# A change to a kernel

A Trainium2 kernel in raw Bass. Each change is traced through the code before it is run; then its result is given, and at the end why.

## The inputs

From the reference program:

~~~python
kernel_name = 'mk_adaln_d1_jaxref_r4_8b40f5'
~~~

The reference program's inputs, by name, type and shape:

~~~text
L0_attn_x: float32 [4, 1024, 256]
L0_attn_Wq: float32 [256, 256]
L0_attn_bq: float32 [256]
L0_attn_Wk: float32 [256, 256]
L0_attn_bk: float32 [256]
L0_attn_Wv: float32 [256, 256]
L0_attn_bv: float32 [256]
L0_ffn_gate_w: float32 [256, 8]
L0_ffn_dense_1_w: float32 [8, 1024, 256]
L0_ffn_dense_1_b: float32 [8, 1024]
L0_ffn_dense_2_w: float32 [8, 256, 512]
L0_ffn_dense_2_b: float32 [8, 256]
L0_c: float32 [4, 256]
L0_wmod: float32 [256, 1536]
~~~

## The kernel

This version passes the check below. Parts that the changes do not touch are left out, as marked.

~~~python
import math
from contextlib import ExitStack
import numpy as np
import concourse.bass as bass
from concourse import mybir
ALU = mybir.AluOpType
ACT = mybir.ActivationFunctionType
F32 = mybir.dt.float32
BF16 = mybir.dt.bfloat16
FP16 = mybir.dt.float16
I32 = mybir.dt.int32
U32 = mybir.dt.uint32
AX_X = mybir.AxisListType.X
P = 128
BATCH, SEQ, D = 4, 1024, 256
TOKENS = BATCH * SEQ
KD = D // P
# ... lines 18 to 20 left out
BLK = 512
NBLK = TOKENS // BLK
TPB = BLK // P
TILES = TOKENS // P
PAIRS = TOKENS * TOP_K
PCOLS = PAIRS // P
SUB = 2
# ... lines 28 to 31 left out
OUT_ROWS = TOKENS + SUB * P
EPS_UNIT, EPS_LN = 1e-8, 1e-5
ALPHA, LIMIT = 1.702, 9.0
KEY, VAL, QRY = 0, 1, 2
SX, SW, SH = 8.0, 64.0, 16.0
SUP = SX * SW
# ... lines 38 to 41 left out
HI, LO = 0, 1
SPLIT = ((HI, HI), (LO, HI), (HI, LO))
WCH = 1024
RE, IM = 0, 1
def psum_plan():
    items = []
    for t in range(-1, NBLK + 2):
        if t + 1 < NBLK:
            items += [("z", t + 1, i) for i in range(6)] + [("ny", t + 1, 0)]
        if 0 <= t < NBLK:
            items.append(("pre", t, 0))
        if t >= 2:
            items.append(("gate", t - 2, 0))
        if 0 <= t < NBLK:
            items.append(("row", t, 0))
    return {item: n for n, item in enumerate(items)}, items
def adaln_moe_kernel(nc, x, wqkv, bqkv, gate_w, w1, b1, w2, b2, c_t, wmod, dft, idft, ident, tri, iota, out):
    place, order = psum_plan()
    ROT = 4
    h_scratch = nc.dram_tensor("h_scratch", (TOKENS, ROW), I32).ap()
    mod_tab = nc.dram_tensor("mod_tab", (BATCH, 4, D), I32).ap()
    x_blk = x.rearrange("(t j p) d -> t p j d", p=P, j=TPB)
    out_blk = out[0:TOKENS, :].rearrange("(t j p) d -> t p j d", p=P, j=TPB)
    hs_blk = h_scratch[:, 0:D].rearrange("(t j p) d -> t p j d", p=P, j=TPB)
    hs_gb = h_scratch[:, D:2 * D].rearrange("(b j p) d -> b p j d", p=P, b=BATCH)
    hs_pw = h_scratch[:, 2 * D:ROW].rearrange("(t p) d -> p t d", p=P)
    with ExitStack() as ctx:
        def sb(name, shape, dt=F32):
            return ctx.enter_context(nc.sbuf_tensor(name, shape, dt))
        def sem(name):
            return ctx.enter_context(nc.semaphore(name))
        def sems(name, n):
            return [sem(f"{name}{i}") for i in range(n)]
        w1_sb = sb("w1_sb", [P, 2, EXPERTS * KD * 2 * HID], FP16)
# ... lines 76 to 83 stand in the diff
            cursor[0] += n
            assert cursor[0] <= REGION, cursor
            return region[:, cursor[0] - n:cursor[0]]
        XS = 4
        x_sb = carve(XS * TPB * D).rearrange("p (s j d) -> p s j d", s=XS, j=TPB)
        n_sb = carve(TPB * D).rearrange("p (j d) -> p j d", j=TPB)
        h_t = carve(KD * BLK).rearrange("p (k n) -> p k n", k=KD)
        z_flat = carve(2 * 6 * BLK)
        z = z_flat.rearrange("p (s c r n) -> p s c r n", s=2, c=3, r=2)
        sq = carve(6 * BLK).rearrange("p (c r n) -> p c r n", c=3, r=2)
        m_flat = carve(2 * 3 * BLK)
        mag = m_flat.rearrange("p (s c n) -> p s c n", s=2, c=3)
        den = carve(BLK)
        rec = carve(BLK)
        uk = carve(2 * BLK).rearrange("p (r n) -> p r n", r=2)
        p_flat = carve(4 * BLK)
        prod = p_flat.rearrange("p (a r n) -> p a r n", a=2, r=2)
        s_flat = carve(4 * BLK)
        s_run = s_flat.rearrange("p (s r n) -> p s r n", s=2, r=2)
        x2 = carve(TPB * D).rearrange("p (j d) -> p j d", j=TPB)
        h2_parts = carve(TPB * D).bitcast(FP16).rearrange("p (j a d) -> p j a d", j=TPB, a=2)
        h2_rows = h2_parts.rearrange("p j a d -> p (j a d)").bitcast(I32).rearrange("p (j d) -> p j d", j=TPB)
        mod_bc = carve(BATCH * 3 * D).rearrange("p (b m d) -> p b m d", b=BATCH, m=3)
# ... lines 107 to 110 left out
        gate_h = carve(KD * EXPERTS).bitcast(FP16).rearrange("p (a k e) -> p a k e", a=2, k=KD)
        tri_sb = carve(2 * P).rearrange("p (a n) -> p a n", a=2)
        bias_f = carve(9)
        sca_t = carve(4 * BATCH).rearrange("p (w k b) -> p w k b", w=2, k=KD)
# ... lines 115 to 181 left out
        ps = ctx.enter_context(nc.psum_tensor("ps", [P, 8, 512], F32))
        TP, OUT, ROT0 = 0, 2, 4
        def rot(item):
            return ps[:, ROT0 + place[item] % ROT, :]
        c_in, sca_in, wmod_in, wraw_in, bq_in, ident_in, const_in, bias_in, mod_out, mod_in = (sem(n) for n in (
            "c_in sca_in wmod_in wraw_in bq_in ident_in const_in bias_in mod_out mod_in").split())
        x_in = sems("x_in", XS)
        x2_out, h2_out = sem("x2_out"), sem("h2_out")
        (sig_done, silu_done, sca_mm, sca_copied, sca_ready, pe_setup, act_setup, mod_mm, mod_copied, mod_ready, ga_ready,
         ln1_stats, ln1_agg, ln1_var, ln1_std, ln1_rstd, n_ready, tp_done, ht_ready, z_mm, z_ready, sq_ready,
         mag_ready, root_ready, eps_ready, den_ready, all_ready, rec_ready, rkv_ready, rq_ready, uk_ready,
         prod_ready, scan_ready, uq_ready, x1_ready, g_ready, nymm, ny_read, ny_absd, ny_rec, ny_unitd, ny_kvd,
         pre_mm, tot_read, ny_sum, ny_done, row_mm, row_ready, idft_done, x2_ready, ln2_stats,
         ln2_agg, ln2_var, ln2_std, ln2_rstd, h2_mid, h2_ready, tp2_done, h2t_ready, gate_mm, gate_ready) = (
            sem(n) for n in (
                "sig_done silu_done sca_mm sca_copied sca_ready pe_setup act_setup mod_mm mod_copied mod_ready ga_ready "
                "ln1_stats ln1_agg ln1_var ln1_std ln1_rstd n_ready tp_done ht_ready z_mm z_ready sq_ready "
                "mag_ready root_ready eps_ready den_ready all_ready rec_ready rkv_ready rq_ready uk_ready "
                "prod_ready scan_ready uq_ready x1_ready g_ready nymm ny_read ny_absd ny_rec ny_unitd ny_kvd "
                "pre_mm tot_read ny_sum ny_done row_mm row_ready idft_done x2_ready ln2_stats "
                "ln2_agg ln2_var ln2_std ln2_rstd h2_mid h2_ready tp2_done h2t_ready gate_mm gate_ready").split())
# ... lines 203 to 212 stand in the diff
            "pw_set pw_ready gb_out pw_out spare_out").split())
        (up_g, up_v, gs_ready, gs_clip, v_ready, h_ready, hid_ready, down_done,
         y_ready, b1_ready) = (sem(n) for n in (
            "up_g up_v gs_ready gs_clip v_ready h_ready hid_ready down_done "
            "y_ready b1_ready").split())
        block = ctx.enter_context(nc.Block())
        def bank_free(e, item):
            n = place[item] - ROT
            if n >= 0:
                kind, t, i = order[n]
                s, v = {"z": (z_ready, 6 * t + i + 1), "ny": (ny_read, t + 1), "pre": (ny_sum, 2 * t + 2),
                        "gate": (gate_ready, t + 1), "row": (row_ready, t + 1)}[kind]
                e.wait_ge(s, v)
        W1_CHUNKS = EXPERTS * KD * 2 * HID // WCH
# ... lines 227 to 240 stand in the diff
            return [w2_sb[:, a, (n - W1_CHUNKS) * WCH:(n - W1_CHUNKS + 1) * WCH] for a in (HI, LO)]
        @block.sync
        def _(sp):
            sp.dma_start(wraw, wqkv).then_inc(wraw_in, 16)
            sp.dma_start(wmod_sb[:, :, 0:2 * D], wmod[:, :, 0:2 * D]).then_inc(sca_in, 16)
            sp.dma_start(x_sb[:, 0], x_blk[0]).then_inc(x_in[0], 16)
# ... lines 247 to 265 stand in the diff
                    load_weights(sp, n)
                sp.wait_ge(h2_lo, t + 1)
                sp.dma_start(hs_blk[t], h2_rows).then_inc(h2_out, 16)
            sp.wait_ge(gate_ready, NBLK)
            sp.wait_ge(x2_out, 16 * NBLK)
            sp.wait_ge(h2_out, 16 * NBLK)
            sp.wait_ge(tp2_done, KD * NBLK)
            sp.wait_ge(idft_done, NBLK)
            sp.dma_start(iota_all, iota).then_inc(iota_in, 16)
            for e in range(EXPERTS):
                if 2 * NBLK + 2 + e < W_CHUNKS:
                    load_weights(sp, 2 * NBLK + 2 + e)
            sp.dma_start(b1_t.rearrange("p e a q -> p (e a q)"), b1).then_inc(bias_in, 16)
            sp.dma_start(b2_bc, b2.partition_broadcast(P)).then_inc(bias_in, 16)
            sp.wait_ge(pw_ready, 1)
            sp.dma_start(hs_pw, pw_row.rearrange("p t a -> p (t a)").bitcast(I32).rearrange("p (t a) -> p t a", a=4)
                         ).then_inc(pw_out, 16)
            sp.wait_ge(gb_out, 16 * BATCH)
            sp.wait_ge(spare_out, 16)
            sp.wait_ge(pw_out, 16)
            for t in range(MOE_TILES):
                sp.wait_ge(gathered[t % XG], 16 * SUB * (t // XG + 1))
                if t >= 2:
                    sp.wait_ge(up_v, 2 * (t - 1))
                for u in range(SUB):
                    sp.dma_start_transpose(xg_t[:, t % 2, :, u * P:(u + 1) * P], xg[:, t % XG, u, 0:2 * D]
                                           ).then_inc(xgt[t % 2], 16)
            for i in range(2):
                sp.wait_ge(scattered[i], 16 * SUB * ((MOE_TILES + 1 - i) // 2))
        @block.tensor
        def _(pe):
            def transform_weights():
                pe.wait_ge(wraw_in, 32)
                for c in range(3):
                    for kd in range(KD):
                        for ke in range(KD):
# ... lines 302 to 307 stand in the diff
                        lhs = dft_sb[:, ke, r * P:(r + 1) * P] if r < 2 else alt_rep
                        mm = pe.matmul(ps[:, 6, 3 * r:3 * r + 3], lhs, bq_sb[:, ke, :],
                                       start=(ke == 0), stop=(ke == KD - 1))
                mm.then_inc(pe_setup, 1)
            def scale_columns():
                pe.wait_ge(sca_in, 16)
                pe.wait_ge(silu_done, 1)
                for w in range(2):
                    for kd in range(KD):
                        for ke in range(KD):
                            at = w * D + kd * P
                            mm = pe.matmul(ps[:, 7, (w * KD + kd) * BATCH:(w * KD + kd + 1) * BATCH],
                                           wmod_sb[:, ke, at:at + P], c_silu[:, ke, :],
                                           start=(ke == 0), stop=(ke == KD - 1))
                mm.then_inc(sca_mm, 1)
            def modulation_rows():
                pe.wait_ge(wmod_in, 16)
                for half in range(2):
                    for ke in range(KD):
                        mm = pe.matmul(ps[0:BATCH, OUT + half, :], c_silu[:, ke, :],
# ... lines 328 to 330 left out
            def transpose_rows(src, t, done):
                for k in range(KD):
                    for j in range(TPB):
                        mm = pe.transpose(ps[:, TP + k, j * P:(j + 1) * P], src[:, j, k * P:(k + 1) * P],
                                          ident_sb[:])
                    mm.then_inc(done, 1)
            def project(t):
                pe.wait_ge(n_ready, TPB * (t + 1))
                if t == 0:
                    pe.wait_ge(ident_in, 16)
                    pe.wait_ge(act_setup, 7)
# ... lines 342 to 347 stand in the diff
                pe.wait_ge(ht_ready, KD * (t + 1))
                for i in range(6):
                    c, r = i // 2, i % 2
                    bank_free(pe, ("z", t, i))
                    for k in range(KD):
                        mm = pe.matmul(rot(("z", t, i)), w_spec[:, c, k, r * P:(r + 1) * P], h_t[:, k, :],
                                       start=(k == 0), stop=(k == KD - 1))
                    mm.then_inc(z_mm, 1)
                bank_free(pe, ("ny", t, 0))
                for j in range(TPB):
                    for k in range(KD):
                        mm = pe.matmul(rot(("ny", t, 0))[:, 3 * j:3 * j + 3], h_t[:, k, j * P:(j + 1) * P],
                                       w_spec[:, :, k, 2 * P], start=(k == 0), stop=(k == KD - 1))
                mm.then_inc(nymm, 1)
            def nyquist_sums(t):
# ... lines 363 to 365 left out
                bank_free(pe, ("pre", t, 0))
                pe.matmul(rot(("pre", t, 0))[:, 0:TPB], tri_sb[:, 0, :], ny_kv, start=True, stop=True)
                pe.matmul(rot(("pre", t, 0))[:, TPB:2 * TPB], tri_sb[:, 1, :], ny_kv, start=True,
                          stop=True).then_inc(pre_mm, 1)
# ... lines 370 to 375 stand in the diff
                        for j in range(TPB):
                            mm = pe.transpose(bank[:, a * BLK + j * P:a * BLK + (j + 1) * P],
                                              h2_parts[:, j, a, k * P:(k + 1) * P], ident_h[:])
                    mm.then_inc(tp2_done, 1)
            def gate(t):
                pe.wait_ge(h2t_ready, KD * (t + 1))
                bank_free(pe, ("gate", t, 0))
                for j in range(TPB):
                    n = 0
                    for k in range(KD):
                        cols = h_t[:, k, :].bitcast(FP16)
                        for xa, wa in SPLIT:
                            mm = pe.matmul(rot(("gate", t, 0))[:, j * EXPERTS:(j + 1) * EXPERTS],
                                           cols[:, xa * BLK + j * P:xa * BLK + (j + 1) * P], gate_h[:, wa, k, :],
# ... lines 390 to 395 stand in the diff
                for j in range(TPB):
                    mm = pe.transpose(rot(("row", t, 0))[0:1, j * P:(j + 1) * P], ny_g[:, j:j + 1], ident_sb[:])
                mm.then_inc(row_mm, 1)
            def inverse(t):
                pe.wait_ge(row_ready, t + 1)
# ... lines 401 to 406 left out
                for j in range(TPB):
                    for r in range(2):
                        mm = pe.matmul(ps[:, OUT + j // 2, (j % 2) * D:(j % 2 + 1) * D],
# ... lines 410 to 416 stand in the diff
                    project(t + 1)
                if t == -1:
                    modulation_rows()
                if t >= 2:
                    gate_rows(t - 2)
                if 0 <= t < NBLK:
# ... lines 423 to 428 stand in the diff
            pe.wait_ge(cast_done, 1)
            pe.matmul(ps[:, 0, :], tri_b[:, 0, :], onehot_b, start=True, stop=True)
            pe.matmul(ps[:, 1, :], tri_b[:, 1, :], onehot_b, start=True, stop=True).then_inc(rank_mm, 1)
            for c in range(PCOLS):
                g = c // GRP % 2
                pe.wait_ge(hi_made, c + 1)
                pe.matmul(ps[:, 2, 0:SLOT_COLS], lo_hot[:, g, c % GRP, :], hi_hot[:, g, c % GRP, :],
                          start=(c == 0), stop=(c == PCOLS - 1)).then_inc(perm_mm, 1)
            YB, GV = 2, 4
            def up(t, s, e, rows):
                pe.wait_ge(xgt[s], 16 * SUB * rows)
                for half in range(2):
                    for a, freed, done in ((0, gs_ready, up_g), (1, v_ready, up_v)):
                        if not isinstance(t, int) or t >= 1:
                            pe.wait_ge(freed, 2 * t + half - 1)
                        for f in (2 * half, 2 * half + 1):
                            n = 0
                            for k in range(KD):
                                for wa in (HI, LO):
                                    w = w1_sb[:, wa, bass.ds(e * (KD * 2 * HID) + (k * 2 + a) * HID + f * P, P)]
                                    for xa in (HI, LO)[:2 - wa]:
                                        mm = pe.matmul(ps[:, GV + 2 * half + a, (f % 2) * MT:(f % 2 + 1) * MT], w,
# ... lines 451 to 454 left out
            def down(t, s, e):
# ... lines 456 to 458 left out
                for u in range(SUB):
                    n = 0
                    for k in range(KF):
                        for wa in (HI, LO):
                            w = w2_sb[:, wa, bass.ds(e * (KF * D) + k * D, D)]
                            for xa in (HI, LO)[:2 - wa]:
                                mm = pe.matmul(ps[:, YB + s, u * D:(u + 1) * D], hid[:, s, xa, k, u * P:(u + 1) * P], w,
# ... lines 466 to 471 left out
            def six_turns(n):
                e = experts(n)
                for m in range(XG):
                    t = XG * n + m
                    up(t + 1, (m + 1) % 2, e[m + 1], 3 * n + (m + 1) // 2 + 1)
# ... lines 477 to 483 stand in the diff
            six_turns(0)
            with pe.Fori(1, SIX) as n:
                six_turns(n)
# ... lines 487 to 494 left out
        def _(act):
            nc.scalar.dma_start(c_sb, c_t).then_inc(c_in, 16)
            nc.scalar.dma_start(dft_sb, dft[:, :, 0:NF]).then_inc(wraw_in, 16)
            nc.scalar.dma_start(ident_sb[:], ident).then_inc(ident_in, 16)
            nc.scalar.dma_start(alt_rep, tri[:, 3, :]).then_inc(bq_in, 16)
            nc.scalar.dma_start(bq_sb, bqkv).then_inc(bq_in, 16)
            nc.scalar.dma_start(idft_sb, idft).then_inc(const_in, 16)
            nc.scalar.dma_start(gate_sb, gate_w).then_inc(const_in, 16)
            nc.scalar.dma_start(tri_sb, tri[:, 0:2, :]).then_inc(const_in, 16)
# ... lines 504 to 517 stand in the diff
                for half in range(2):
                    act.wait_ge(mod_mm, half + 1)
                    nc.scalar.activation(mod_rows[:, 2 * half:2 * half + 2, :],
                                         ps[0:BATCH, OUT + half, :].rearrange("b (m d) -> b m d", m=2),
                                         ACT.Copy).then_inc(mod_copied, 1)
# ... lines 523 to 525 left out
            def spectra(t):
# ... lines 527 to 529 left out
                for k in range(KD):
# ... lines 531 to 535 left out
                    nc.scalar.activation(h_t[:, k, :], ps[:, TP + k, :], ACT.Identity,
                                         bias=sca_t[:, 0, k, b:b + 1],
                                         scale=sca_t[:, 1, k, b:b + 1]).then_inc(ht_ready, 1)
            def evacuate(t):
# ... lines 540 to 544 left out
                for i in range(6):
                    c, r = i // 2, i % 2
                    act.wait_ge(z_mm, 6 * t + i + 1)
                    nc.scalar.activation(z[:, t % 2, c, r, :], rot(("z", t, i)), ACT.Identity,
# ... lines 549 to 558 left out
            def roots(t):
                act.wait_ge(mag_ready, t + 1)
                nc.scalar.activation(mag[:, t % 2], mag[:, t % 2], ACT.Sqrt).then_inc(root_ready, 1)
            def gate_rows(t):
                for k in range(KD):
# ... lines 564 to 566 left out
                    nc.scalar.activation(h_t[:, k, :].bitcast(FP16), ps[:, TP + k, :].bitcast(FP16),
                                         ACT.Copy).then_inc(h2t_ready, 1)
            def gate(t):
                act.wait_ge(gate_mm, t + 1)
                nc.scalar.activation(gates[:, t * TPB:(t + 1) * TPB, :],
                                     rot(("gate", t, 0))[:, 0:TPB * EXPERTS].rearrange("p (j e) -> p j e", j=TPB),
                                     ACT.Copy, scale=1.0 / (SX * SW)).then_inc(gate_ready, 1)
            def split_rows(t):
                act.wait_ge(h2_ready, TPB * (t + 1))
                if t == 0:
                    act.wait_ge(mod_out, 16)
                if t >= 1:
                    act.wait_ge(h2_out, 16 * t)
                    act.wait_ge(tp2_done, KD * t)
# ... lines 581 to 592 stand in the diff
                nc.scalar.activation(prod[0:1, 0, IM, :], rot(("row", t, 0))[0:1, :], ACT.Copy).then_inc(row_ready, 1)
            weights_in()
            project(1)
            for t in range(-1, NBLK + 2):
# ... lines 597 to 600 left out
                    gate_rows(t - 2)
                if t + 1 < NBLK:
                    squares(t + 1)
                if t == -1:
# ... lines 605 to 626 stand in the diff
            def gate_half(t, e):
                for half in range(2):
                    act.wait_ge(up_g, 2 * t + half + 1)
                    if half == 0 and (not isinstance(t, int) or t >= 1):
                        act.wait_ge(h_ready, t)
                    for f in range(2):
                        ins = nc.scalar.activation(gs[:, 2 * half + f, :], ps[:, 4 + 2 * half, f * MT:(f + 1) * MT],
                                                   ACT.Gelu_apprx_sigmoid, scale=1.0 / SUP,
                                                   bias=b1_t[:, bass.ds(e, 1), 0, 2 * half + f])
                    ins.then_inc(gs_ready, 1)
            def high(t, s):
# ... lines 638 to 640 left out
                nc.scalar.activation(hid[:, s, HI], vv[:, s], ACT.Copy, scale=SH / SUP).then_inc(hid_hi, 1)
# ... lines 642 to 665 left out
        def _(dve):
            V = nc.vector
            dve.wait_ge(sig_done, 1)
            V.tensor_tensor(c_silu, c_sb, c_sig, ALU.mult).then_inc(silu_done, 1)
            dve.wait_ge(silu_done, 1)
            def gate_parts():
# ... lines 672 to 681 stand in the diff
                V.tensor_scalar(sca_t[:, 1], sca_t[:, 1], 1.0, None, ALU.add).then_inc(sca_ready, 1)
            def modulation():
                dve.wait_ge(mod_copied, 2)
                g = mod_rows[:, 0::3, :]
                V.tensor_scalar(mod_tmp, g, 0.0, 2.0, ALU.is_ge, ALU.mult).then_inc(mod_ready, 1)
                dve.wait_ge(mod_ready, 1)
                V.scalar_tensor_tensor(out=g, in0=g, scalar=-1.0, in1=g, op0=ALU.mult,
                                       op1=ALU.max).then_inc(mod_ready, 1)
                V.tensor_scalar(mod_rows[:, 2, :], mod_rows[:, 2, :], 1.0, SX, ALU.add, ALU.mult).then_inc(mod_ready, 1)
                V.tensor_scalar(mod_rows[:, 1, :], mod_rows[:, 1, :], SX, None, ALU.mult).then_inc(mod_ready, 1)
# ... lines 692 to 694 left out
                V.scalar_tensor_tensor(out=g, in0=mod_tmp, scalar=-1.0, in1=g, op0=ALU.add,
                                       op1=ALU.mult).then_inc(mod_ready, 1)
            def moments(src, w, t, s_stats, s_agg, s_var, mvt, sd):
# ... lines 698 to 703 left out
                V.tensor_scalar(sd, mvt[:, :, 1], EPS_LN, None, ALU.add).then_inc(s_var, 1)
# ... lines 705 to 707 left out
            def ln1_rows(t):
                dve.wait_ge(ln1_std, t + 1)
                V.reciprocal(rstd[:, t % 2, :], rstd[:, t % 2, :]).then_inc(ln1_rstd, 1)
                dve.wait_ge(ln1_rstd, t + 1)
                if t >= 1:
                    dve.wait_ge(tp_done, KD * t)
                for j in range(TPB):
                    V.tensor_scalar(n_sb[:, j, :], x_sb[:, t % XS, j, :], mv1[:, t % 2, j, 0:1],
                                    rstd[:, t % 2, j:j + 1], ALU.subtract, ALU.mult).then_inc(n_ready, 1)
            def nyquist_units(t):
                dve.wait_ge(nymm, t + 1)
                V.tensor_tensor(ny, rot(("ny", t, 0))[:, 0:3 * TPB].rearrange("p (j c) -> p j c", j=TPB),
                                bias_f[:, 6:9].unsqueeze(1).to_broadcast([P, TPB, 3]), ALU.add).then_inc(ny_read, 1)
                dve.wait_ge(ny_read, t + 1)
                V.scalar_tensor_tensor(out=ny_abs, in0=ny, scalar=-1.0, in1=ny, op0=ALU.mult,
                                       op1=ALU.max).then_inc(ny_absd, 1)
                dve.wait_ge(ny_absd, 2 * t + 1)
                V.tensor_scalar(ny_abs, ny_abs, EPS_UNIT, None, ALU.add).then_inc(ny_absd, 1)
# ... lines 726 to 728 left out
                V.tensor_tensor(ny_unit, ny, ny_abs, ALU.mult).then_inc(ny_unitd, 1)
                dve.wait_ge(ny_unitd, t + 1)
                V.tensor_tensor(ny_kv, ny_unit[:, :, KEY], ny_unit[:, :, VAL], ALU.mult).then_inc(ny_kvd, 1)
            def nyquist_apply(t):
# ... lines 733 to 737 left out
                V.tensor_copy(ny_pre, rot(("pre", t, 0))[:, 0:TPB]).then_inc(ny_sum, 1)
                dve.wait_ge(tot_read, 2 * t + 1)
                s = t % 2
                V.tensor_tensor_scan(ny_tot[:, s, 1:TPB + 1], rot(("pre", t, 0))[:, TPB:2 * TPB],
                                     ny_unit[:, :, QRY], ny_tot[:, s, 0:1], ALU.add, ALU.bypass).then_inc(tot_read, 1)
                dve.wait_ge(tot_read, 2 * t + 2)
                dve.wait_ge(ny_sum, 2 * t + 1)
                V.tensor_tensor(ny_pre, ny_pre, ny_tot[:, s, 0:TPB], ALU.add).then_inc(ny_sum, 1)
                dve.wait_ge(ny_sum, 2 * t + 2)
                V.tensor_tensor(ny_g, ny_pre, ny_unit[:, :, QRY], ALU.mult).then_inc(ny_done, 1)
# ... lines 748 to 762 stand in the diff
                V.tensor_tensor(z[:, s, QRY], z[:, s, QRY], mag[:, s, QRY, :].unsqueeze(1).to_broadcast([P, 2, BLK]),
                                ALU.mult).then_inc(uq_ready, 1)
                V.tensor_tensor(uk, z[:, s, KEY], mag[:, s, KEY, :].unsqueeze(1).to_broadcast([P, 2, BLK]),
                                ALU.mult).then_inc(uk_ready, 1)
# ... lines 767 to 769 left out
                for a in range(2):
                    V.tensor_tensor(prod[:, a], z[:, s, VAL], uk[:, a, :].unsqueeze(1).to_broadcast([P, 2, BLK]),
                                    ALU.mult).then_inc(prod_ready, 1)
# ... lines 773 to 776 left out
                V.tensor_tensor_scan(s_run[:, s, RE, :], prod[:, 0, RE, :], prod[:, 1, IM, :],
                                     0.0 if first else s_run[:, 1 - s, RE, BLK - 1:BLK],
                                     ALU.add, ALU.subtract).then_inc(scan_ready, 1)
                V.tensor_tensor_scan(s_run[:, s, IM, :], prod[:, 0, IM, :], prod[:, 1, RE, :],
                                     0.0 if first else s_run[:, 1 - s, IM, BLK - 1:BLK],
                                     ALU.add, ALU.add).then_inc(scan_ready, 1)
            def unbind(t):
                dve.wait_ge(x1_ready, 2 * (t + 1))
                V.tensor_tensor(prod[:, 0, RE, :], prod[:, 0, RE, :], prod[:, 1, IM, :], ALU.add).then_inc(g_ready, 1)
                V.tensor_tensor(prod[:, 0, IM, :], prod[:, 1, RE, :], prod[:, 0, IM, :], ALU.subtract).then_inc(g_ready, 1)
            def magnitudes(t):
                dve.wait_ge(sq_ready, 3 * (t + 1))
                V.tensor_tensor(mag[:, t % 2], sq[:, :, RE, :], sq[:, :, IM, :], ALU.add).then_inc(mag_ready, 1)
# ... lines 790 to 800 stand in the diff
                    dve.wait_ge(h2_lo, t)
                V.tensor_tensor(x2, ps[:, OUT:OUT + 2, :].rearrange("p a (j d) -> p (a j) d", d=D),
                                x_sb[:, t % XS], ALU.add).then_inc(x2_ready, 1)
                dve.wait_ge(x2_ready, t + 1)
                moments(x2, 1, t, ln2_stats, ln2_agg, ln2_var, mv[:, 1], rstd[:, 2, :])
            def ln2_rows(t):
# ... lines 807 to 810 left out
                for j in range(TPB):
                    V.scalar_tensor_tensor(out=x2[:, j, :], in0=x2[:, j, :], scalar=mv[:, 1, j, 0:1],
                                           in1=mod_bc[:, b, 2, :], op0=ALU.subtract, op1=ALU.mult).then_inc(h2_mid, 1)
                dve.wait_ge(ln2_rstd, t + 1)
                for j in range(TPB):
                    dve.wait_ge(h2_mid, TPB * t + j + 1)
# ... lines 817 to 824 stand in the diff
                if 0 <= t < NBLK:
                    nyquist_units(t)
                    bind(t)
# ... lines 828 to 836 left out
                if t == -1:
                    ln1_rows(1)
                    modulation()
                    magnitudes(0)
                if t >= 0 and t + 2 < NBLK:
                    ln1_rows(t + 2)
                if t >= 1:
# ... lines 844 to 852 stand in the diff
                steps[0] += 1
                ins.then_inc(route, 1)
                dve.wait_ge(route, steps[0])
            dve.wait_ge(gate_ready, NBLK)
# ... lines 857 to 859 left out
            dve.wait_ge(iota_in, 16)
# ... lines 861 to 864 left out
            V.tensor_tensor(pw_tmp[:, 0, :], best[:, :, 1], best[:, :, 0], ALU.subtract).then_inc(w_sub, 1)
# ... lines 866 to 870 left out
            step(V.tensor_tensor(onehot, pick[:].unsqueeze(2).to_broadcast([P, PCOLS, EXPERTS]),
                                 iota_sb[:, 0:EXPERTS].unsqueeze(1).to_broadcast([P, PCOLS, EXPERTS]), ALU.is_equal))
# ... lines 873 to 877 left out
            step(V.tensor_scalar(pw_tmp[:, 0, :], pw_tmp[:, 1, :], 1.0, None, ALU.add))
            step(V.reciprocal(pw_row[:, :, 0], pw_tmp[:, 0, :]))
            step(V.tensor_tensor(pw_tmp[:, 1, :], pw_row[:, :, 0], pw_tmp[:, 1, :], ALU.mult))
            V.tensor_tensor(pw_row[:, :, 1], pw_tmp[:, 1, :], pw_row[:, :, 0], ALU.subtract).then_inc(pw_ready, 1)
# ... lines 882 to 910 left out
            for c in range(PCOLS):
# ... lines 912 to 917 left out
                V.tensor_scalar(hi_hot[:, g, c % GRP, :], iota_sb[:, 0:SLOT_COLS], slot_hl[:, 1, c:c + 1],
                                pair_no[:, c:c + 1], ALU.is_equal, ALU.mult).then_inc(hi_made, 1)
# ... lines 920 to 928 left out
            V.scalar_tensor_tensor(out=te_word, in0=sixes[:, 1:SIX + 2, 0], scalar=float(8 ** XG), in1=words,
                                   op0=ALU.mult, op1=ALU.add).then_inc(tiles_ready, 1)
# ... lines 931 to 938 left out
            V.tensor_scalar(gather_idx, perm[:, 1, :], -1.0, 0.0, ALU.add, ALU.max).then_inc(tiles_ready, 1)
# ... lines 940 to 943 left out
            V.scalar_tensor_tensor(out=scatter_idx, in0=perm[:, 1, :], scalar=-1.0, in1=perm[:, 2, :],
                                   op0=ALU.add, op1=ALU.add).then_inc(tiles_ready, 1)
            dve.wait_ge(tiles_ready, 3)
            dve.wait_ge(bias_in, 16 * 2)
            V.tensor_scalar(b1_t[:, :, 1, :], b1_t[:, :, 1, :], 1.0, SUP, ALU.add, ALU.mult).then_inc(b1_ready, 1)
# ... lines 949 to 951 left out
            def hidden(t, s, e):
# ... lines 953 to 963 left out
                V.scalar_tensor_tensor(out=vv[:, s], in0=vv[:, s], scalar=(1.0 - LIMIT) * SUP, in1=gs,
                                       op0=ALU.max, op1=ALU.mult).then_inc(h_ready, 1)
            def low(t, s):
                dve.wait_ge(hid_hi, t + 1)
                V.scalar_tensor_tensor(out=hid[:, s, LO], in0=vv[:, s], scalar=SH / SUP, in1=hid[:, s, HI],
                                       op0=ALU.mult, op1=ALU.subtract).then_inc(hid_ready, 1)
            def rows_out(t, s, q, e, free):
                for u in range(SUB):
                    V.tensor_scalar(pw_now[:, s, u:u + 1], weights[:, q, u, 1:2], second[:, bass.ds(SUB * t + u, 1)],
                                    weights[:, q, u, 0:1], ALU.mult, ALU.add).then_inc(pw_set, 1)
# ... lines 974 to 976 left out
                for u in range(SUB):
                    V.scalar_tensor_tensor(out=y_sb[:, s, u, :], in0=ps[:, 2 + s, u * D:(u + 1) * D],
                                           scalar=1.0 / (SH * SW), in1=b2_bc[:, bass.ds(e * D, D)],
                                           op0=ALU.mult, op1=ALU.add).then_inc(y_mid, 1)
                for u in range(SUB):
                    dve.wait_ge(pw_set, SUB * t + u + 1)
                    dve.wait_ge(y_mid, SUB * t + u + 1)
                    V.scalar_tensor_tensor(out=y_sb[:, s, u, :], in0=y_sb[:, s, u, :], scalar=pw_now[:, s, u:u + 1],
                                           in1=gains[:, q, u, :], op0=ALU.mult, op1=ALU.mult).then_inc(y_ready, 1)
# ... lines 986 to 1006 left out
                turn(t + m, m, m, e[m + 1], e[m], 16 * SUB * ((t + m) // 2))
            rows_out(t + 2, 0, 2, e[2], 16 * SUB * ((t + 2) // 2))
        @block.gpsimd
# ... lines 1010 to 1023 stand in the diff
                    for r in range(2):
                        ins = G.tensor_tensor(prod[:, a, r, :], s_run[:, s, a, :], z[:, s, QRY, r, :], ALU.mult)
                    ins.then_inc(x1_ready, 1)
                if s == 0:
                    if b == 0:
                        pool.wait_ge(const_in, 48)
                        pool.wait_ge(mod_in, 16)
                    if b >= 2:
                        pool.wait_ge(idft_done, 2 * (b - 1))
# ... lines 1033 to 1039 stand in the diff
                at = SUB * t + u
                if t >= XG:
                    pool.wait_ge(xgt[t % 2], 16 * SUB * ((t - XG) // 2 + 1))
                    pool.wait_ge(y_ready, at - XG * SUB + 1)
                G.indirect_dma_start(out=xg_rows[:, t % XG, u, :], out_offset=None, in_=h_scratch,
                                     in_offset=bass.IndirectOffsetOnAxis(ap=gather_idx[:, at:at + 1], axis=0)
                                     ).then_inc(gathered[t % XG], 16)
            def scatter(t, u):
                at = SUB * t + u
                pool.wait_ge(y_ready, at + 1)
                if u == 0 and t >= 1:
                    pool.wait_ge(scattered[1 - t % 2], 16 * SUB * ((t + 1) // 2))
                G.indirect_dma_start(out=out,
                                     out_offset=bass.IndirectOffsetOnAxis(ap=scatter_idx[:, at:at + 1], axis=0),
                                     in_=y_sb[:, t % 2, u, :], in_offset=None, compute_op=ALU.add
# ... lines 1055 to 1057 left out
            pool.wait_ge(gb_out, 16 * BATCH)
            pool.wait_ge(spare_out, 16)
# ... lines 1060 to 1119 left out
~~~

## The check

Each version is built for the chip and then run in the instruction-level simulator with its race detector on. The run must end, and the outputs must be finite and agree with the reference within bounds. A version can fail by a data race, a semaphore race, a deadlock, NaN or inf, wrong values, a read of memory that it has not written, or a refusal by the build. The simulator fills memory that was never written with NaN and refuses most reads of bytes that still belong to an earlier tile. The race detector takes semaphore waits and drains, with what follows from them, as order. Queue order serves between TensorE's matmuls and transposes, except in the row-tile case below; on another engine it does not order a compute instruction's write after an earlier compute instruction's read, whatever the distance. It also counts as data races, when nothing orders them, two engines on one PSUM bank and 32-partition quadrant, reads included; two matmuls from different row tiles of one tiling mode into one bank and quadrant; and two Pool instructions in which different Q7 cores both read or both write the same 16 partitions, the cores being counted from each operand's start partition. A wait on an engine's compute instruction covers its earlier compute instructions. Most reads of SBUF or PSUM bytes last written under another tensor's name are refused, padding included.

## Change 1, to the kernel above

~~~diff
--- before.py
+++ after.py
@@ -76,8 +76,11 @@
         w_stage = sb("w_stage", [P, 2, WCH])
         ident_sb = sb("ident_sb", [P, P])
         ident_h = sb("ident_h", [P, P], FP16)
+        ident_sw = sb("ident_sw", [P, P])
+        ident_neg = sb("ident_neg", [P, P], FP16)
+        gb_bc = sb("gb_bc", [P, 2, D])
         gates = sb("gates", [P, TILES, EXPERTS])
-        REGION = 33296
+        REGION = 33616
         region = sb("region", [P, REGION])
         cursor = [0]
         def carve(n):
@@ -203,10 +206,10 @@
         (route, cast_done, rank_mm, w_exp, hi_made, perm_mm, tiles_ready, w_sub) = (
             sem(n) for n in "route cast_done rank_mm w_exp hi_made perm_mm tiles_ready w_sub".split())
         w_in = sems("w_in", 2)
-        iota_in = sem("iota_in")
+        iota_in, gb_in = sem("iota_in"), sem("gb_in")
         w_lo = sems("w_lo", 2)
-        w_scaled, w_hi, gate_split, h2_hi, h2_lo, hid_hi, y_mid = (sem(n) for n in (
-            "w_scaled w_hi gate_split h2_hi h2_lo hid_hi y_mid").split())
+        lo_mm, w_scaled, w_hi, gate_split, h2_hi, h2_lo, hid_hi, y_mid = (sem(n) for n in (
+            "lo_mm w_scaled w_hi gate_split h2_hi h2_lo hid_hi y_mid").split())
         gathered = sems("gathered", XG)
         xgt, scattered = sems("xgt", 2), sems("scattered", 2)
         pw_set, pw_ready, gb_out, pw_out, spare_out = (sem(n) for n in (
@@ -227,14 +230,12 @@
         W_CHUNKS = W1_CHUNKS + EXPERTS * KF * D // WCH
         def load_weights(sp, n):
             if n >= 2:
-                sp.wait_ge(w_lo[n % 2], n // 2)
+                sp.wait_ge(w_lo[n % 2], low_count(n - 2))
             src = w1[:, n * WCH:(n + 1) * WCH] if n < W1_CHUNKS else w2[:, (n - W1_CHUNKS) * WCH:
                                                                          (n - W1_CHUNKS + 1) * WCH]
             sp.dma_start(w_stage[:, n % 2, :], src).then_inc(w_in[n % 2], 16)
-        def scaled_first(n):
-            return n % 2 == 0 or n >= 2 * NBLK
-        def high_count(n):
-            return n + 1 if n >= 2 * NBLK else n + 2 if n % 2 == 0 else n
+        def low_count(n):
+            return 2 * (n // 2 + 1) if n < 2 * NBLK else NBLK + n // 2 + 1
         def parts_of(n):
             if n < W1_CHUNKS:
                 return [w1_sb[:, a, n * WCH:(n + 1) * WCH] for a in (HI, LO)]
@@ -247,19 +248,26 @@
             sp.dma_start(wmod_sb[:, :, 2 * D:6 * D], wmod[:, :, 2 * D:6 * D]).then_inc(wmod_in, 16)
             for t in range(1, XS):
                 sp.dma_start(x_sb[:, t], x_blk[t]).then_inc(x_in[t], 16)
-            sp.dma_start(out[TOKENS:OUT_ROWS, :], x[0:OUT_ROWS - TOKENS, :]).then_inc(spare_out, 16)
             for n in range(2):
                 load_weights(sp, n)
             sp.wait_ge(mod_ready, 6)
             sp.dma_start(mod_tab, mod_rows.bitcast(I32)).then_inc(mod_out, 16)
             sp.wait_ge(mod_out, 16)
             sp.dma_start(mod_bc.bitcast(I32), mod_tab[:, 0:3, :].partition_broadcast(P)).then_inc(mod_in, 16)
+            sp.dma_start(gb_bc[:].bitcast(I32), mod_tab[0:2, 3, :].partition_broadcast(P)).then_inc(gb_in, 16)
             for t in range(NBLK):
                 sp.wait_ge(x2_ready, t + 1)
                 sp.dma_start(out_blk[t], x2).then_inc(x2_out, 16)
-                if t < BATCH:
-                    gain = mod_tab[t, 3, :].partition_broadcast(P).unsqueeze(1).to_broadcast([P, SEQ // P, D])
-                    sp.dma_start(hs_gb[t], gain).then_inc(gb_out, 16)
+                if t == 2:
+                    sp.wait_ge(gb_out, 16 * 2)
+                    sp.dma_start(gb_bc[:].bitcast(I32), mod_tab[2:4, 3, :].partition_broadcast(P)).then_inc(gb_in, 16)
+                b = t if t < 2 else t - 1
+                if t != 2 and b < BATCH:
+                    sp.wait_ge(gb_in, 16 * (b // 2 + 1))
+                    gain = gb_bc[:, b % 2, :].bitcast(I32).unsqueeze(1).to_broadcast([P, SEQ // P, D])
+                    sp.dma_start(hs_gb[b], gain).then_inc(gb_out, 16)
+                if t == BATCH + 1:
+                    sp.dma_start(out[TOKENS:OUT_ROWS, :].rearrange("(u p) d -> p u d", p=P), gb_bc[:, 0:SUB, :]).then_inc(spare_out, 16)
                 if t + XS < NBLK:
                     sp.dma_start(x_sb[:, (t + XS) % XS], x_blk[t + XS]).then_inc(x_in[t % XS], 16)
                 for n in (2 * t + 2, 2 * t + 3):
@@ -302,6 +310,7 @@
                             mm = pe.matmul(ps[:, c * KD + kd, 0:NF], wraw[:, c, ke, kd * P:(kd + 1) * P],
                                            dft_sb[:, ke, :], start=(ke == 0), stop=(ke == KD - 1))
                         mm.then_inc(pe_setup, 1)
+                scale_columns()
                 pe.wait_ge(bq_in, 32)
                 for r in range(3):
                     for ke in range(KD):
@@ -342,6 +351,8 @@
                     pe.wait_ge(sca_copied, 1)
                 if t >= 1:
                     pe.wait_ge(ht_ready, KD * t)
+                if t >= 3:
+                    pe.wait_ge(w_lo[1], 2 * (t - 2))
                 if t >= 4:
                     pe.wait_ge(h2t_ready, KD * (t - 3))
                 transpose_rows(n_sb, t, tp_done)
@@ -370,6 +381,8 @@
             def gate_rows(t):
                 pe.wait_ge(h2_lo, t + 1)
                 pe.wait_ge(ht_ready, KD * min(t + 4, NBLK))
+                if t >= 1:
+                    pe.wait_ge(w_lo[1], 2 * min(t + 1, NBLK))
                 for k in range(KD):
                     bank = ps[:, TP + k, :].bitcast(FP16)
                     for a in (HI, LO):
@@ -390,6 +403,16 @@
                                            start=(n == 0), stop=(n == 3 * KD - 1))
                             n += 1
                 mm.then_inc(gate_mm, 1)
+            def low_weights(t):
+                pe.wait_ge(gate_split, 4)
+                for i in range(4):
+                    n, at = 2 * t + i // 2, (i % 2) * BLK
+                    pe.wait_ge(w_hi, n + 1)
+                    if i >= 2:
+                        pe.wait_ge(w_lo[0], 2 * t + i - 1)
+                    pe.matmul(ps[:, TP + i % 2, :], ident_sw[:], w_stage[:, n % 2, at:at + BLK], start=True, stop=False)
+                    pe.matmul(ps[:, TP + i % 2, :], ident_neg[:], parts_of(n)[HI][:, at:at + BLK],
+                              start=False, stop=True).then_inc(lo_mm, 1)
             def nyquist_row(t):
                 pe.wait_ge(ny_done, t + 1)
                 bank_free(pe, ("row", t, 0))
@@ -410,7 +433,6 @@
                                        prod[:, 0, r, j * P:(j + 1) * P], idft_ga[:, (t // 2) % 2, r, :],
                                        start=(r == 0), stop=(r == 1))
                 mm.then_inc(idft_done, 1)
-            scale_columns()
             transform_weights()
             for t in range(-1, NBLK + 2):
                 if t + 1 < NBLK:
@@ -423,6 +445,8 @@
                     nyquist_sums(t)
                 if t >= 2:
                     gate(t - 2)
+                if 1 <= t <= NBLK:
+                    low_weights(t - 1)
                 if 0 <= t < NBLK:
                     nyquist_row(t)
                     inverse(t)
@@ -477,7 +501,7 @@
                     down(t, m % 2, e[m])
             pe.wait_ge(w_hi, W_CHUNKS)
             for i in range(2):
-                pe.wait_ge(w_lo[i], W_CHUNKS // 2)
+                pe.wait_ge(w_lo[i], low_count(W_CHUNKS - 2 + i))
             pe.wait_ge(tiles_ready, 3)
             e = experts(0)
             up(0, 0, e[0], 1)
@@ -504,14 +528,14 @@
             act.wait_ge(c_in, 16)
             nc.scalar.activation(c_sig, c_sb, ACT.Sigmoid).then_inc(sig_done, 1)
             def weights_in():
-                act.wait_ge(sca_mm, 1)
-                nc.scalar.activation(sca_t.rearrange("p w k b -> p (w k b)"), ps[:, 7, 0:4 * BATCH],
-                                     ACT.Copy).then_inc(sca_copied, 1)
                 for n in range(6):
                     act.wait_ge(pe_setup, n + 1)
                     nc.scalar.activation(w_spec[:, n // KD, n % KD, :], ps[:, n, 0:NF], ACT.Copy).then_inc(act_setup, 1)
                     if n == 3:
                         project(0)
+                act.wait_ge(sca_mm, 1)
+                nc.scalar.activation(sca_t.rearrange("p w k b -> p (w k b)"), ps[:, 7, 0:4 * BATCH],
+                                     ACT.Copy).then_inc(sca_copied, 1)
                 act.wait_ge(pe_setup, 7)
                 nc.scalar.activation(bias_f, ps[:, 6, 0:9], ACT.Copy).then_inc(act_setup, 1)
             def modulation_rows():
@@ -581,12 +605,18 @@
                 nc.scalar.activation(h2_parts[:, :, HI, :], x2, ACT.Copy).then_inc(h2_hi, 1)
             def split_weights(n):
                 act.wait_ge(w_in[n % 2], 16 * (n // 2 + 1))
-                if scaled_first(n):
-                    nc.scalar.activation(w_stage[:, n % 2, :], w_stage[:, n % 2, :], ACT.Copy,
-                                         scale=SW).then_inc(w_scaled, 1)
-                    act.wait_ge(w_scaled, n // 2 + 1 if n < 2 * NBLK else n - NBLK + 1)
-                nc.scalar.activation(parts_of(n)[HI], w_stage[:, n % 2, :], ACT.Copy,
-                                     scale=1.0 if scaled_first(n) else SW).then_inc(w_hi, 1)
+                nc.scalar.activation(parts_of(n)[HI], w_stage[:, n % 2, :], ACT.Copy, scale=SW).then_inc(w_hi, 1)
+            def split_scaled(n):
+                act.wait_ge(w_in[n % 2], 16 * (n // 2 + 1))
+                nc.scalar.activation(w_stage[:, n % 2, :], w_stage[:, n % 2, :], ACT.Copy,
+                                     scale=SW).then_inc(w_scaled, 1)
+                act.wait_ge(w_scaled, n - 2 * NBLK + 1)
+                nc.scalar.activation(parts_of(n)[HI], w_stage[:, n % 2, :], ACT.Copy).then_inc(w_hi, 1)
+            def low_weights(t):
+                for i in range(4):
+                    act.wait_ge(lo_mm, 4 * t + i + 1)
+                    nc.scalar.activation(parts_of(2 * t + i // 2)[LO][:, (i % 2) * BLK:(i % 2 + 1) * BLK],
+                                         ps[:, TP + i % 2, :], ACT.Copy).then_inc(w_lo[i // 2], 1)
             def nyquist_row(t):
                 act.wait_ge(row_mm, t + 1)
                 act.wait_ge(g_ready, 2 * (t + 1))
@@ -605,22 +635,23 @@
                     modulation_rows()
                 if t >= 2:
                     gate(t - 2)
+                if 1 <= t <= NBLK:
+                    low_weights(t - 1)
                 if 0 <= t < NBLK:
                     nyquist_row(t)
                 if 1 <= t <= NBLK:
                     std2(t - 1)
                 if t >= 0 and t + 2 < NBLK:
                     project(t + 2)
-                if 0 <= t < NBLK:
-                    split_weights(2 * t + 1)
                 if t + 1 < NBLK:
                     roots(t + 1)
+                if 1 <= t <= NBLK:
+                    split_rows(t - 1)
                 if 0 <= t < NBLK:
                     split_weights(2 * t)
-                if 1 <= t <= NBLK:
-                    split_rows(t - 1)
+                    split_weights(2 * t + 1)
             for n in range(2 * NBLK, W_CHUNKS):
-                split_weights(n)
+                split_scaled(n)
                 if n == 2 * NBLK + 2:
                     act.wait_ge(w_sub, 1)
                     nc.scalar.activation(pw_tmp[:, 1, :], pw_tmp[:, 0, :], ACT.Exp).then_inc(w_exp, 1)
@@ -672,10 +703,12 @@
                 dve.wait_ge(ident_in, 16)
                 dve.wait_ge(const_in, 48)
                 V.tensor_copy(ident_h[:], ident_sb[:]).then_inc(gate_split, 1)
+                V.tensor_scalar(ident_sw[:], ident_sb[:], SW, None, ALU.mult).then_inc(gate_split, 1)
+                V.tensor_scalar(ident_neg[:], ident_sb[:], -1.0, None, ALU.mult).then_inc(gate_split, 1)
                 V.tensor_scalar(gate_sb, gate_sb, SW, None, ALU.mult).then_inc(gate_split, 1)
-                dve.wait_ge(gate_split, 2)
+                dve.wait_ge(gate_split, 4)
                 V.tensor_copy(gate_h[:, HI], gate_sb).then_inc(gate_split, 1)
-                dve.wait_ge(gate_split, 3)
+                dve.wait_ge(gate_split, 5)
                 V.tensor_tensor(gate_h[:, LO], gate_sb, gate_h[:, HI], ALU.subtract).then_inc(gate_split, 1)
             def scale_columns():
                 dve.wait_ge(sca_copied, 1)
@@ -748,15 +781,18 @@
             def bind(t):
                 s = t % 2
                 dve.wait_ge(root_ready, t + 1)
-                V.tensor_scalar(mag[:, s], mag[:, s], EPS_UNIT, None, ALU.add).then_inc(eps_ready, 1)
+                V.tensor_scalar(mag[:, s, VAL, :], mag[:, s, VAL, :], EPS_UNIT, None, ALU.add).then_inc(eps_ready, 1)
                 dve.wait_ge(eps_ready, t + 1)
-                V.tensor_tensor(den, mag[:, s, KEY, :], mag[:, s, VAL, :], ALU.mult).then_inc(den_ready, 1)
+                V.scalar_tensor_tensor(out=den, in0=mag[:, s, KEY, :], scalar=EPS_UNIT, in1=mag[:, s, VAL, :],
+                                       op0=ALU.add, op1=ALU.mult).then_inc(den_ready, 1)
                 dve.wait_ge(den_ready, t + 1)
-                V.tensor_tensor(rec, den, mag[:, s, QRY, :], ALU.mult).then_inc(all_ready, 1)
+                V.scalar_tensor_tensor(out=rec, in0=mag[:, s, QRY, :], scalar=EPS_UNIT, in1=den,
+                                       op0=ALU.add, op1=ALU.mult).then_inc(all_ready, 1)
                 dve.wait_ge(all_ready, t + 1)
                 V.reciprocal(rec, rec).then_inc(rec_ready, 1)
                 dve.wait_ge(rec_ready, t + 1)
-                V.tensor_tensor(mag[:, s, KEY, :], rec, mag[:, s, QRY, :], ALU.mult).then_inc(rkv_ready, 1)
+                V.scalar_tensor_tensor(out=mag[:, s, KEY, :], in0=mag[:, s, QRY, :], scalar=EPS_UNIT, in1=rec,
+                                       op0=ALU.add, op1=ALU.mult).then_inc(rkv_ready, 1)
                 dve.wait_ge(rkv_ready, t + 1)
                 V.tensor_tensor(mag[:, s, QRY, :], rec, den, ALU.mult).then_inc(rq_ready, 1)
                 dve.wait_ge(rq_ready, t + 1)
@@ -790,11 +826,6 @@
             def low_rows(t):
                 dve.wait_ge(h2_hi, t + 1)
                 V.tensor_tensor(h2_parts[:, :, LO, :], x2, h2_parts[:, :, HI, :], ALU.subtract).then_inc(h2_lo, 1)
-            def low_weights(n):
-                dve.wait_ge(w_hi, high_count(n))
-                hi, lo = parts_of(n)
-                V.scalar_tensor_tensor(out=lo, in0=w_stage[:, n % 2, :], scalar=SW, in1=hi,
-                                       op0=ALU.mult, op1=ALU.subtract).then_inc(w_lo[n % 2], 1)
             def residual(t):
                 dve.wait_ge(idft_done, t + 1)
                 if t >= 1:
@@ -817,8 +848,8 @@
                     V.scalar_tensor_tensor(out=x2[:, j, :], in0=x2[:, j, :], scalar=rstd[:, 2, j:j + 1],
                                            in1=mod_bc[:, b, 1, :], op0=ALU.mult, op1=ALU.add).then_inc(h2_ready, 1)
             ln1_moments(0)
+            ln1_rows(0)
             scale_columns()
-            ln1_rows(0)
             ln1_moments(1)
             gate_parts()
             for t in range(-1, NBLK + 1):
@@ -844,9 +875,7 @@
                     if t == 1:
                         dve.wait_ge(mod_in, 16)
                     ln2_rows(t - 1)
-                if 0 <= t < NBLK:
-                    low_weights(2 * t + 1)
-                if t >= 1:
+                if t >= NBLK - 1:
                     low_rows(t - 1)
             steps = [0]
             def step(ins):
@@ -1010,14 +1039,17 @@
         def _(pool):
             G = nc.gpsimd
             def low_weights(n):
-                pool.wait_ge(w_hi, high_count(n))
+                pool.wait_ge(w_hi, n + 1)
                 hi, lo = parts_of(n)
                 G.tensor_tensor(lo, w_stage[:, n % 2, :], hi, ALU.subtract).then_inc(w_lo[n % 2], 1)
+            def low_rows(t):
+                pool.wait_ge(h2_hi, t + 1)
+                G.tensor_tensor(h2_parts[:, :, LO, :], x2, h2_parts[:, :, HI, :], ALU.subtract).then_inc(h2_lo, 1)
             for t in range(NBLK):
                 s, b = t % 2, t // 2
-                if t >= 1:
+                if t >= 2:
                     pool.wait_ge(all_ready, t + 1)
-                    low_weights(2 * (t - 1))
+                    low_rows(t - 2)
                 pool.wait_ge(uq_ready, t + 1)
                 pool.wait_ge(scan_ready, 2 * (t + 1))
                 for a in range(2):
@@ -1033,7 +1065,6 @@
                     for r in range(2):
                         ins = G.tensor_tensor(idft_ga[:, b % 2, r, :], idft_sb[:, r, :], mod_bc[:, b, 0, :], ALU.mult)
                     ins.then_inc(ga_ready, 1)
-            low_weights(2 * NBLK - 2)
             for n in range(2 * NBLK, W_CHUNKS):
                 low_weights(n)
             def gather(t, u):
~~~

### Trace

1. Hunks in order.
- SBUF: `ident_sw` (512 B), `ident_neg` (256 B) and `gb_bc` (2048 B) are new, and REGION grows by 320 words.
- Semaphores: `gb_in` and `lo_mm` are new.
- `load_weights` waits by `low_count`.
- SP: the gains pass through `gb_bc`, and the spare rows of `out` now come from it at t=5.
- PE: `scale_columns` moves behind the six weight transforms; there are new waits on `w_lo[1]` and a new `low_weights` in banks TP, TP+1; the final waits change.
- ACT: `sca_t` is copied later, `split_weights` leaves the stage unscaled, `split_scaled` and `low_weights` are new, and the loop order changes.
- DVE: `gate_split` counts change, `bind` folds EPS, `low_weights` goes, `ln1_rows(0)` goes first, and `low_rows` runs only for t>=7.
- Pool: `low_rows(t-2)` replaces the even weight chunks.

2. Space. f reaches 3, so HID=512. Eight experts fit the base-8 words, giving W_CHUNKS=16+8=24. `w1_sb` takes 65536 B, `w_stage` 8192, `ident_sb` 512, `ident_h` 256 and `gates` 1024. The region takes 134464 and the new tensors 2816. The sum is 212800 B. The Trainium skill's SBUF page gives about 208 KiB usable, so very little remains. `w2_sb` as a separate 32768 B tensor would already have overflowed the passing kernel, so it must lie in the region; its line is left out. No printed carve uses the added 320 words, and a larger region does not fail the cursor assert.

3. Do the `w_lo` counts agree? ACT increments `w_lo[i // 2]` for i=0..3, which is two per chunk. After t=0 each is 2, after t=3 each is 8, after t=7 each is 16. `low_count(0)`=2, `low_count(14)`=16 and `low_count(16)`=8+8+1=17, which is Pool's first increment. `low_count(22)`=20, and chunks 16, 18, 20, 22 add four to 16. The odd side also ends at 20. Can Pool's increment mix with ACT's? Pool waits `w_hi >= 17`, and ACT issues that after all its `w_lo` increments. They are ordered.

4. Banks TP and TP+1. In PE `low_weights(t)`, i=2 reuses TP after `w_lo[0] >= 2t+1`, and i=3 reuses TP+1 after 2t+2: exactly the ACT copies of i=0 and i=1. `project(3)` at iteration 2 waits `w_lo[1] >= 2`, the end of `low_weights(0)`. `project(7)` waits 10, the end of `low_weights(4)` at iteration 5. Is `gate_rows(0)` unguarded, since its wait starts at t>=1? It runs in iteration 2 behind `project(3)`, which already waited for 2. `gate_rows(7)` waits 16.

5. The other direction: `low_weights(t-1)` overwrites what ACT may still read. For t>=2, `gate(t-2)` has waited `h2t_ready >= KD*(t-1)`. For t=1, `project(2)` waited `ht_ready >= 6`. Both cover the reads. The last copies precede ACT's `gate(7)`, and DVE waits `gate_ready >= 8` before the routing that leads to `cast_done`, so the rank matmuls are ordered too.

6. Values and operands of the pair of matmuls. SW·w starts the group over one whole bank of 512 fp32 columns, and −hi accumulates with `start=False`. No other group is open in that bank between them. The result is SW·w−hi, as before. `gate_split >= 4` covers both new identities, and the HI/LO gate parts moved to counts 5 and 6 with waits 4 and 5. `ident_h` was formerly ordered through DVE's `h2_lo`; now Pool's `low_rows(0)` waits `all_ready >= 3`, a later DVE result, so the chain remains.

7. Stage reuse. Chunk n+2 is loaded after `w_lo` of chunk n; that ACT copy waited `lo_mm`, which follows both PE reads, and ACT's own hi read precedes `w_hi`, which PE waited for. In the tail `w_scaled` now starts at 0, and `n - 2*NBLK + 1` gives 1 for n=16 and 8 for n=23. No mismatch.

8. `h2_lo` has two producers. Pool t=2..7 does rows 0..5; DVE t=7 and 8 does rows 6 and 7, eight in all. `residual(k)` waits k. ACT's `std2(t-1)` and DVE's `ln2_rows(t-1)` place `residual(t-1)` in iteration t; its call is left out. It then needs Pool's `low_rows(t-2)`, whose wait `all_ready >= t+1` comes from `bind(t)` in the same iteration, earlier. The seventh increment on DVE comes after `residual(6)` waited 6, so it cannot overtake Pool.

9. Reads by Pool: `h2_hi` carries ACT's waits for `h2_ready`, `h2_out` and `tp2_done`, so x2 is written and the old LO is free. The operands are SBUF only and cover 128 partitions, so each core keeps its own.

10. Could there be a deadlock? Take iteration 4. PE `gate_rows(2)` needs `h2_lo >= 3`: Pool t=4, needing `bind(4)`, with roots from ACT iteration 3, and `h2_hi >= 3` from ACT iteration 3. PE `low_weights(3)` needs `w_hi >= 8` from ACT iteration 3, hence chunks loaded in SP iteration 2 after `x2_ready >= 3`, `w_lo` of `low_weights(2)` (ACT iteration 3, earlier) and `h2_lo >= 2` (Pool t=3). ACT's `low_weights` now precedes `split_weights` within an iteration, as this needs. Last: SP t=7 waits `w_lo` 16 from iteration 8, then `h2_lo >= 8` from DVE t=8, which waits `split_rows(7)`, also iteration 8. No cycle.

11. Startup: `scale_columns` on PE needs only DMA, `silu_done` and bank 7; `project(0)` still waits `sca_copied`. ACT's `project(0)` runs at n=3, so DVE's `ln1_rows(0)` can finish before `scale_columns`.

12. `bind`: den=(K+e)(V+e), rec=1/((Q+e)den), KEY=(Q+e)rec=1/den, QRY=rec·den=1/(Q+e). Each rewrite follows a wait covering the prior read. Same values.

13. Gains: t=0,1 store b=0,1 after `gb_in` 16. t=2 waits `gb_out` 32, then reloads. t=3,4 store b=2,3 after 32. t=5 writes 256 finite spare rows. Shapes [P,2,D] and [P,8,D] match, and `gb_out` reaches 64. Pool still waits `spare_out` before scattering.

14. Removed DVE waits on `w_hi` and the early `h2_hi`: the printed consumers keep own semaphores (`idft_done`, `h2_lo`, `root_ready`); several waits in `bind` and `nyquist_apply` are left out. The riskiest new access is PE's reuse of TP banks, closed by `w_lo[1]` and the gate's `h2t_ready`. The residual risk is the thin SBUF margin and unseen waits. The forecast is a pass.

Verdict before the run: it passes the check (chance of passing: 77 in 100).

### Result

The version passed the check. It also gave the right result on a Trainium2 chip.

## Why change 1 passed

A near version deadlocked:

~~~text
DeadlockException: Deadlock detected!
simulate(): machine quiescent with 14 timeline(s) still parked — deadlock:
  Core 0: PE waits for DVE, DVE waits for ACT, ACT waits for PE.
  The program has branches, so an instruction said to be still to come may never run.
  Core 0: PE is stuck at I-513 (Matmult, kernel.py:410): ny_read (Sem153) is 2 and must be >= 3. DVE I-7887 (TensorTensor, kernel.py:749) would add 1, but comes 17 instructions after I-7862, where DVE is stuck; 5 more instructions would add to it.
[cut]
~~~

From that version to this one:

~~~diff
--- before.py
+++ after.py
@@ -53,6 +53,4 @@
         if t >= 2:
             items.append(("gate", t - 2, 0))
-        if 1 <= t <= NBLK:
-            items += [("lo", t - 1, i) for i in range(4)]
         if 0 <= t < NBLK:
             items.append(("row", t, 0))
@@ -227,5 +225,5 @@
                 kind, t, i = order[n]
                 s, v = {"z": (z_ready, 6 * t + i + 1), "ny": (ny_read, t + 1), "pre": (ny_sum, 2 * t + 2),
-                        "gate": (gate_ready, t + 1), "lo": (w_lo[i // 2 % 2], 2 * t + i % 2 + 1), "row": (row_ready, t + 1)}[kind]
+                        "gate": (gate_ready, t + 1), "row": (row_ready, t + 1)}[kind]
                 e.wait_ge(s, v)
         W1_CHUNKS = EXPERTS * KD * 2 * HID // WCH
@@ -354,4 +352,6 @@
                 if t >= 1:
                     pe.wait_ge(ht_ready, KD * t)
+                if t >= 3:
+                    pe.wait_ge(w_lo[1], 2 * (t - 2))
                 if t >= 4:
                     pe.wait_ge(h2t_ready, KD * (t - 3))
@@ -382,4 +382,6 @@
                 pe.wait_ge(h2_lo, t + 1)
                 pe.wait_ge(ht_ready, KD * min(t + 4, NBLK))
+                if t >= 1:
+                    pe.wait_ge(w_lo[1], 2 * min(t + 1, NBLK))
                 for k in range(KD):
                     bank = ps[:, TP + k, :].bitcast(FP16)
@@ -407,7 +409,8 @@
                     n, at = 2 * t + i // 2, (i % 2) * BLK
                     pe.wait_ge(w_hi, n + 1)
-                    bank_free(pe, ("lo", t, i))
-                    pe.matmul(rot(("lo", t, i)), ident_sw[:], w_stage[:, n % 2, at:at + BLK], start=True, stop=False)
-                    pe.matmul(rot(("lo", t, i)), ident_neg[:], parts_of(n)[HI][:, at:at + BLK],
+                    if i >= 2:
+                        pe.wait_ge(w_lo[0], 2 * t + i - 1)
+                    pe.matmul(ps[:, TP + i % 2, :], ident_sw[:], w_stage[:, n % 2, at:at + BLK], start=True, stop=False)
+                    pe.matmul(ps[:, TP + i % 2, :], ident_neg[:], parts_of(n)[HI][:, at:at + BLK],
                               start=False, stop=True).then_inc(lo_mm, 1)
             def nyquist_row(t):
@@ -614,5 +617,5 @@
                     act.wait_ge(lo_mm, 4 * t + i + 1)
                     nc.scalar.activation(parts_of(2 * t + i // 2)[LO][:, (i % 2) * BLK:(i % 2 + 1) * BLK],
-                                         rot(("lo", t, i)), ACT.Copy).then_inc(w_lo[i // 2], 1)
+                                         ps[:, TP + i % 2, :], ACT.Copy).then_inc(w_lo[i // 2], 1)
             def nyquist_row(t):
                 act.wait_ge(row_mm, t + 1)
~~~

The easiest break was the home of the low-part products. PE's `low_weights` needs four bank uses per block, and ACT must copy them early in its iteration, before `std2`, `project(t + 2)` and `roots(t + 1)`.

In the near version the plan held `("lo", t - 1, i)` and `ROT` is 4. At t=1 the order is ny 2, pre 1, lo 0..3, so `bank_free` for `("lo", 0, 2)` looks four items back to `("ny", 2, 0)` and asks `ny_read >= 3`. The message shows exactly that wait, with the value at 2. The third increment comes from `nyquist_units(2)`, which DVE reaches in iteration 2. DVE was parked on ACT, likely on a result that ACT issues after `low_weights(0)` (the pair is not named), and ACT waits for PE, likely for `lo_mm`.

This version takes the products out of the rotation and puts them in `ps[:, TP + i % 2, :]`. Reuse now asks `pe.wait_ge(w_lo[0], 2 * t + i - 1)`, 1 and 2 for t=0, which ACT's own copies of i=0 and i=1 supply. Later transposes are held by `pe.wait_ge(w_lo[1], 2 * (t - 2))` and `2 * min(t + 1, NBLK)`; `gate_rows(0)` stands behind `project(3)`. The deciding rule, from code and message, is that a bank wait must not need work behind its own result.

The trace in hindsight. Steps 4, 5 and 10 decided it: `project(3)` waits 2, `project(7)` waits 10, `gate_rows(7)` waits 16, `project(2)` waits `ht_ready` 6, and the iteration-4 chain needs only earlier work. The recount agrees, as it does for 212800 B, `low_count` 17 and 20, `gate_split` 4 to 6 and `gb_out` 64. Step 2's base-8 reading of the expert count and its placing of `w2_sb` are guesses; step 8's `residual` call and step 14's unseen waits in `bind` and `nyquist_apply` rest on left-out lines. The pass settles the thin SBUF margin for the build and those waits for the checker; the chip run gave the right result. The trace did not weigh the rotating banks as an alternative home.

To carry over. When new matmuls are put into a rotating PSUM plan, count back by the rotation depth and find which engine iteration frees that item; if that engine first needs the new product's consumer to move on, the plan deadlocks. When they share fixed banks instead, check the waits of every later writer of those banks.
